# A change to a kernel

A Trainium2 kernel in raw Bass. Each change is traced through the code before it is run; then its result is given, and at the end why.

## The inputs

The reference program's inputs, by name, type and shape:

~~~text
x: float32 [4, 512, 256]
cond_1024: float32 [4, 256]
L0_cond_adaln_mamba_w: float32 [256, 768]
L0_cond_adaln_mamba_b: float32 [768]
L0_cond_adaln_mlp_w: float32 [256, 768]
L0_cond_adaln_mlp_b: float32 [768]
L0_cond_mlp_w1: float32 [256, 512]
L0_cond_mlp_w2: float32 [256, 512]
L0_cond_mlp_w3: float32 [512, 256]
L0_cond_fwd_in_w: float32 [256, 1024]
L0_cond_fwd_xproj_w: float32 [512, 640]
L0_cond_fwd_dt_bias: float32 [512]
L0_cond_fwd_A_log: float32 [512, 64]
L0_cond_fwd_D: float32 [512]
L0_cond_fwd_out_w: float32 [512, 256]
L0_cond_bwd_in_w: float32 [256, 1024]
L0_cond_bwd_xproj_w: float32 [512, 640]
L0_cond_bwd_dt_bias: float32 [512]
L0_cond_bwd_A_log: float32 [512, 64]
L0_cond_bwd_D: float32 [512]
L0_cond_bwd_out_w: float32 [512, 256]
L1_cond_mat_qkv_w: float32 [768, 256]
L1_cond_q_bias: float32 [256]
L1_cond_v_bias: float32 [256]
L1_cond_scale_mul: float32 [1, 16, 1, 1]
L1_cond_proj_w: float32 [256, 256]
L1_cond_proj_b: float32 [256]
L1_cond_ada_w: float32 [1536, 256]
L1_cond_ada_b: float32 [1536]
L1_cond_fc1_w: float32 [1024, 256]
L1_cond_fc1_b: float32 [1024]
L1_cond_fc2_w: float32 [256, 1024]
L1_cond_fc2_b: float32 [256]
~~~

## The kernel

This version passes the check below. Parts that the changes do not touch are left out, as marked.

~~~python
from contextlib import ExitStack
import concourse.bass as bass
from concourse import mybir
F32 = mybir.dt.float32
BF16 = mybir.dt.bfloat16
ALU = mybir.AluOpType
ACT = mybir.ActivationFunctionType
AX = mybir.AxisListType
P = 128
B = 4
L = 512
D = 256
DI = 512
NS = 64
HID = 512
FF = 1024
H = 16
HD = D // H
TT = L // P
KD = D // P
KI = DI // P
KH = HID // P
KF = FF // P
# ... lines 24 to 26 left out
STEPS = TT * NG
# ... lines 28 to 38 left out
PAIR = 2
PAIRS = KI // PAIR
ROWS = 4
TURNS = NS // ROWS
HALF = ROWS // 2
SLOTS = 2
BATCH_ROWS = 2 * NS
# ... lines 46 to 51 stand in the diff
INFLOW_BANKS = 2
GUEST_BANK = 2
SUM_LAG = KI + 2
# ... lines 55 to 76 left out
EPS_MAMBA = 1e-5
EPS_LN = 1e-6
EPS_NORM = 1e-12
MAX_SCALE_MUL = 4.605170185988092
SHIFT, SCALE = 0, 1
GATE_MAMBA, GATE_MLP, GAMMA1, GAMMA2 = range(4)
Q_BIAS, V_BIAS, PROJ_B, FC2_B = range(4)
# ... lines 84 to 106 left out
def build(nc, inp, out):
    ctx = ExitStack()
    with ctx:
        def sb(name, shape, dtype=F32):
            return ctx.enter_context(nc.sbuf_tensor(name, shape, dtype))
        def sem(name):
            return ctx.enter_context(nc.semaphore(name))
        ident = sb("ident", [P, P])
# ... lines 115 to 118 left out
        gate = sb("gate", [P, 4, D])
        minus_half = sb("minus_half", [P, 1])
        in_w = sb("in_w", [P, KD, 2 * DI])
        fc1_w = in_w
        xproj_w = sb("xproj_w", [P, KI, DI + 2 * NS])
        fc2_w = xproj_w[:].rearrange("p k n -> p (k n)")[:, 0:KF * D].rearrange("p (k d) -> p k d", d=D)
# ... lines 125 to 131 left out
        out_w = sb("out_w", [P, 2, KI, D])
        w3 = sb("w3", [P, KH, D])
        qkv_w = sb("qkv_w", [P, KD, 3 * D])
        row_b = sb("row_b", [P, 4, D])
# ... lines 136 to 138 left out
        proj_w = sb("proj_w", [P, KD, D])
        fc1_b = sb("fc1_b", [P, KF])
        x_in = sb("x_in", [P, TT, D])
        x_ahead = sb("x_ahead", [P, TT, D])
        stats = sb("stats", [P, TT, 6])
        mean_var = sb("mean_var", [P, TT, 2])
        var_eps = sb("var_eps", [P, TT])
        std = sb("std", [P, TT])
        rstd = sb("rstd", [P, TT])
        x_norm = sb("x_norm", [P, TT, D])
        h_ssm = sb("h_ssm", [P, KD, L])
        xs = sb("xs", [P, KI, L])
        silu_z = sb("silu_z", [P, 2, TT, DI])
        dt = sb("dt", [P, 2, KI, L])
        part = sb("part", [P, KI, L])
        dtx = part
        x_ssm, x_mlp = [part[:, 2 * i:2 * i + 2, :].rearrange("p r l -> p (r l)").rearrange("p (t d) -> p t d", d=D) for i in range(2)]
        x_att = x_ssm
# ... lines 157 to 159 left out
        inflow_tok = sb("inflow_tok", [P, SLOTS, TT - 1, DI])
        y_gated = sb("y_gated", [P, 2, KI, L])
        decay = sb("decay", [P, SLOTS * KI, L])
        states = sb("states", [P, SLOTS * KI, L])
        c_rows = sb("c_rows", [P, 2, HALF, L])
        c_spill = nc.dram_tensor("c_spill", [2 * B, TURNS, 2, HALF * L], F32).ap()
# ... lines 166 to 172 stand in the diff
        gate_all = decay[:].rearrange("p k l -> p (k l)").rearrange("p (b g d) -> p b g d", b=B, g=4)
# ... lines 174 to 179 stand in the diff
        qk_sq = state[:, :, :]
        v_ones = silu_z[:, 1, :, :].rearrange("p k (h e) -> p k h e", e=LANE)
# ... lines 182 to 191 left out
        o_rows = state[:, 0:2, :].rearrange("p r l -> p (r l)").rearrange("p (t d) -> p t d", d=D)
        o_t = state[:, 2:2 + KD, :]
        silu_a = state
        ab = after_inflow[:, 0:KH, :]
        gelu_h = y_gated[:, :, :, :].rearrange("p a k l -> p (a k) l")
        banks = [ctx.enter_context(nc.psum_tensor(f"bank{i}", [P, 512], F32))[:] for i in range(8)]
        guest = banks[GUEST_BANK:GUEST_BANK + 2]
        first_loaded = sem("first_loaded")
        ssm_loaded = sem("ssm_loaded")
        rest_loaded = sem("rest_loaded")
        x_loaded = sem("x_loaded")
        ahead_loaded = sem("ahead_loaded")
        gate_loaded = sem("gate_loaded")
        gate_spilled = sem("gate_spilled")
        fc2_loaded = sem("fc2_loaded")
# ... lines 207 to 227 left out
        ln_stat = sem("ln_stat")
        ln_aggr = sem("ln_aggr")
        ln_var = sem("ln_var")
# ... lines 231 to 250 left out
        c_loaded = [sem("c_loaded_first"), sem("c_loaded_second")]
# ... lines 252 to 260 left out
        dtx_tok_ready = sem("dtx_tok_ready")
# ... lines 262 to 265 left out
        scanned = sem("scanned")
        weighed = sem("weighed")
# ... lines 268 to 277 stand in the diff
        mlp_ready = sem("mlp_ready")
        qkv_mm = sem("qkv_mm")
        q_ready = sem("q_ready")
        k_ready = sem("k_ready")
        v_ready = sem("v_ready")
        sq_ready = sem("sq_ready")
# ... lines 284 to 304 left out
        o_t_ready = sem("o_t_ready")
        pads_zero = sem("pads_zero")
        fc1_mm = sem("fc1_mm")
        fc1_ready = sem("fc1_ready")
        FIRST = ["cond", "mod_w", "mod_b", "gate_w", "gate_b"]
        SSM = ["dt_b", "a_log", "d_skip", "out_w"]
        REST = ["w3", "qkv_w", "row_b", "scale_mul", "proj_w", "fc1_b"]
        home = dict(cond=cond[:], mod_w=mod_w, mod_b=mod_b[:], gate_w=gate_w, gate_b=gate_b, dt_b=dt_b[:], a_log=a_log[:],
                    d_skip=d_skip[:], out_w=out_w[:], w3=w3[:], qkv_w=qkv_w[:], row_b=row_b[:], scale_mul=scale_mul[:],
                    proj_w=proj_w[:], fc1_b=fc1_b[:])
        ROW_INPUTS = ("gate_b", "row_b", "scale_mul")
        def load(eng, name, signal):
            src = inp[name].partition_broadcast(P) if name in ROW_INPUTS else inp[name]
            if name == "scale_mul":
                src = inp[name][0, :].partition_broadcast(P)
            eng.dma_start(home[name], src).then_inc(signal, 16)
        RES = 4
        x_of = [x_in, x_ssm, x_mlp, x_att, x_out]
# ... lines 323 to 339 left out
        def _(sp):
# ... lines 341 to 355 left out
            def spread_rows(b, r):
                n, m, half = b * 2 + r // NS, r % NS // ROWS, r % ROWS // HALF
# ... lines 358 to 376 left out
            sp.wait_ge(b_tok_mm, 1)
            for kc in range(KI):
                load_xproj(1, kc)
            def batch(b, last):
                for r in range(0, BATCH_ROWS, HALF):
                    d, at = r // NS, r % NS
                    if at == 0:
                        sp.wait_ge(c_spilled, (b * 2 + d + 1) * 16)
                    spread_rows(b, r)
                    if d == 0 and at == 2:
                        sp.dma_start(x_in[:], x_rows[b]).then_inc(x_loaded, 16)
                    if d == 0 and at == 4 and not last:
                        sp.dma_start(x_ahead[:], x_rows[b + 1]).then_inc(ahead_loaded, 16)
# ... lines 390 to 395 stand in the diff
                        sp.wait_ge(in_mm, (b * 2 + d + 2) * 2 * KI)
                    if at in (24, 26):
                        if d == 0 and not last:
                            load_in(0, (at - 24) // HALF)
                        elif (d == 0) == last:
                            load_fc1((at - 24) // HALF)
                    if at == 54 and (d == 0 or not last):
                        sp.wait_ge(b_tok_mm, b * 2 + d + 2)
# ... lines 404 to 407 left out
                sp.wait_ge(mlp_mm, (b + 1) * 2 * KH)
                sp.dma_start(fc2_w, inp["fc2_w"]).then_inc(fc2_loaded, 16)
                if not last:
                    sp.wait_ge(lanes_turned, (b + 1) * NG)
                    sp.wait_ge(fc1_mm, (b + 1) * KF)
                    for kc in range(KD):
                        load_in(1, kc)
# ... lines 415 to 421 stand in the diff
            sp.wait_ge(out_stored, 16 * (B + 1))
        @block.gpsimd
        def _(pool):
            pool.memset(ident[:], 0.0).then_inc(ident_zero, 1)
            pool.wait_ge(ident_zero, 1)
            pool.affine_select(out=ident[:], in_=ident[:], compare_op=ALU.not_equal, fill=1.0, base=0,
# ... lines 428 to 430 left out
            for d in range(2):
                for k in range(KI):
                    pool.tensor_scalar(d_diag[:, d, k, :], ident[:], d_skip[:, d, k:k + 1], None,
                                       ALU.mult).then_inc(diag_ready, 1)
# ... lines 435 to 437 left out
            pool.sem_inc(weighed, WEIGH_CREDIT)
            def prepare(n, d, s):
                if s in DTX_AT:
                    k = DTX_AT.index(s)
                    pool.wait_ge(dt_ready, n * KI + k + 1)
                    pool.tensor_tensor(dtx[:, k, :], dt[:, d, k, :], xs[:, k, :], ALU.mult).then_inc(dtx_ready, 1)
            def look_ahead(b, s):
                if s == AHEAD_POWER_AT:
                    pool.wait_ge(ahead_var, b + 1)
                    pool.tensor_tensor(rstd[:], var_eps[:], minus_half[:].to_broadcast([P, TT]), ALU.pow).then_inc(ahead_power, 1)
# ... lines 448 to 454 stand in the diff
                    pool.tensor_tensor(pair, pair, c_row, ALU.mult).then_inc(weighed, 1)
            for s in range(NS):
                look_ahead(0, s)
            for s in range(NS):
                prepare(0, 0, s)
            def batch(b, last):
                for r in range(BATCH_ROWS):
                    d, s = r // NS, r % NS
                    weigh(b, r)
                    if d == 0 or not last:
# ... lines 465 to 480 stand in the diff
        def _(act):
            act.wait_ge(first_loaded, 16 * len(FIRST))
# ... lines 483 to 487 left out
            def ln(b, i):
                n = (b * 3 + i - 1) * TT
                def shift(t):
                    act.wait_ge(ln_turned, n + t + 1)
                    for f in range(KD):
                        act.activation(h_t[:, f, t * P:(t + 1) * P], banks[LN_BANK + t % 2][:, f * P:(f + 1) * P], ACT.Identity,
                                       bias=mod[:, i, SHIFT, f, b:b + 1], scale=mod[:, i, SCALE, f, b:b + 1]).then_inc(ln_ready, 1)
                for t in range(TT):
                    act.wait_ge(ln_var, n + t + 1)
# ... lines 497 to 503 stand in the diff
            def prepare(n, d, s):
                if s in TANH_AT:
                    m = TANH_AT.index(s)
                    if m == 0:
                        act.preload_act_table_set("exp_and_others")
                    act.wait_ge(in_mm, n * 2 * KI + m + 1)
                    if m >= KI:
                        act.wait_ge(in_ready, n * 2 * KI + m - KI + 1)
                    act.activation(part[:, m % KI, :], guest[m % 2], ACT.Tanh).then_inc(tanh_ready, 1)
                if s in DT_EXP_AT:
                    k = DT_EXP_AT.index(s)
                    if k == 0:
                        act.preload_act_table_set("natural_log_exp_and_others")
                    act.wait_ge(dt_capped, n * KI + k + 1)
                    act.activation(part[:, k, :], part[:, k, :], ACT.Exp).then_inc(dt_exp, 1)
                if s in DT_LOG_AT:
                    k = DT_LOG_AT.index(s)
                    act.wait_ge(dt_exp, n * KI + k + 1)
                    act.activation(part[:, k, :], part[:, k, :], ACT.Ln, bias=1.0).then_inc(dt_log, 1)
                if s == B_COPY_AT:
                    act.wait_ge(b_tok_mm, n + 1)
                    act.activation(b_tok[:, d, :, :].rearrange("p t s -> p (t s)"), guest[1][:, 0:TT * NS],
                                   ACT.Copy).then_inc(b_tok_ready, 1)
                if s in DTX_COPY_AT:
                    k = DTX_COPY_AT.index(s)
                    act.wait_ge(dtx_turned, n * KI + k + 1)
                    act.activation(dtx_tok[:, d, :, k * P:(k + 1) * P], guest[k % 2].rearrange("p (t c) -> p t c", c=P),
                                   ACT.Copy).then_inc(dtx_tok_ready, 1)
# ... lines 532 to 558 left out
            def batch(b, last):
                for r in range(BATCH_ROWS):
                    d, s = r // NS, r % NS
# ... lines 562 to 564 left out
                    if d == 0 or not last:
                        prepare(b * 2 + d + 1, 1 - d, s)
# ... lines 567 to 577 stand in the diff
                    act.activation(silu_a[:, m, :], banks[m], ACT.Silu).then_inc(mlp_silu, 1)
                ln(b, 2)
                def root(t):
                    act.wait_ge(norm_sq_ready, b * TT + t + 1)
# ... lines 582 to 588 stand in the diff
                for i in range(1, 2 * NG):
                    g = i // 2
                    act.wait_ge(qk_turned, b * 2 * NG + i + 1)
                    to = k_t[:, g, :] if i % 2 else q_t[:, g, :]
                    act.activation(to, banks[TURN_BANK + i % 2], ACT.Copy).then_inc(qk_t_ready, 1)
                def lanes(g):
                    act.wait_ge(pv_mm, (b * NG + g + 1) * TT)
                    act.activation(o_lanes[:, g, :], banks[7], ACT.Copy).then_inc(lanes_ready, 1)
                act.wait_ge(q_max_turned, b * NG + 1)
                act.activation(q_t[:, 0, :], banks[7], ACT.Copy).then_inc(q_max_ready, 1)
                for v in range(UNITS):
                    g, at = v // STEPS, v % STEPS
# ... lines 601 to 604 left out
                                   scale=-1.0).then_inc(probs_t_ready, 1)
                    if g and at == HG - 1:
# ... lines 607 to 617 stand in the diff
        def _(pe):
            pe.wait_ge(ident_ready, 1)
            pe.wait_ge(first_loaded, 16 * len(FIRST))
            pe.wait_ge(cond_ready, 1)
            pe.sem_inc(inflow_turned, TILE_CREDIT)
            pe.sem_inc(summed, TILE_CREDIT)
            for i in range(4):
                c = cond if i < 2 else silu_cond
                for w in range(2):
                    for f in range(KD):
                        at = ((i * 2 + w) * KD + f) * B
# ... lines 629 to 647 left out
            def ln_turn(b, i, t):
                n = (b * 3 + i - 1) * TT + t
                pe.wait_ge(ln_norm, n + 1)
                if t > 1:
                    pe.wait_ge(ln_ready, (n - 1) * KD)
                for f in range(KD):
                    last = pe.transpose(banks[LN_BANK + t % 2][:, f * P:(f + 1) * P], x_norm[:, t, f * P:(f + 1) * P], ident[:])
                last.then_inc(ln_turned, 1)
            def ln_wait(b, i, t):
                pe.wait_ge(ln_ready, ((b * 3 + i - 1) * TT + t + 1) * KD)
            def ln(b, i):
# ... lines 659 to 671 stand in the diff
                        else:
                            pe.wait_ge(dtx_tok_ready, n * KI)
                    elif kc == 0:
                        pe.wait_ge(in_ready, n * 2 * KI + m - 1)
                    if m < KI:
# ... lines 677 to 698 stand in the diff
                                    pe.wait_ge(h_low_ready, ahead)
                            elif m == 1:
                                pe.wait_ge(c_t_ready, n + 1)
                                if ahead is not None:
# ... lines 703 to 712 stand in the diff
                        pe.wait_ge(dt_ready, n * KI + KI - 1)
                    for kc in range(KI):
                        last = pe.matmul(guest[1][:, t * NS:(t + 1) * NS], xs[:, kc, t * P:(t + 1) * P],
                                         xproj_w[:, kc, DI:DI + NS], start=(kc == 0), stop=(kc == KI - 1))
# ... lines 717 to 743 left out
            def turn_inflow(b, r, k):
# ... lines 745 to 748 left out
                pe.wait_ge(scanned, row * KI + k - INFLOW_BANKS + 1 + TILE_CREDIT)
                to = banks[k % INFLOW_BANKS]
                for t in range(TT - 1):
                    pe.transpose(to[:, t * P:(t + 1) * P], inflow_tok[:, r % SLOTS, t, k * P:(k + 1) * P], ident[:])
# ... lines 753 to 759 stand in the diff
                                     ident[:], is_transpose=True, start=False, stop=True, skip_group_check=True)
                last.then_inc(summed, 1)
            def skip_term(b, d, t):
                if d == 1:
                    pe.wait_ge(y_ready, b * 2 * TT + t + 1)
# ... lines 765 to 769 left out
            def scan_row(b, r, last):
                d, s = r // NS, r % NS
                for k in range(KI):
                    turn_inflow(b, r, k)
                    back = r * KI + k - SUM_LAG
                    if s == 1:
                        if d == 1 and k == 0:
                            sum_up(b, NS - 1, 2)
                            sum_up(b, NS - 1, 3)
                        skip_term(b, d, k)
                        if k == KI - 1:
                            sum_up(b, r - 1, 0)
# ... lines 782 to 829 stand in the diff
                for m in range(KH):
                    for w in range(2):
                        for kc in range(KD):
# ... lines 833 to 847 stand in the diff
                        pe.matmul(banks[QK_BANK + t % 2], h_t[:, kc, t * P:(t + 1) * P], qkv_w[:, kc, 0:2 * D],
                                  start=(kc == 0), stop=(kc == KD - 1))
# ... lines 850 to 855 stand in the diff
                            pe.wait_ge(qk_t_ready, b * (2 * NG - 1) + 2 * (g - 1) + i)
                        for t in range(TT):
                            pe.wait_ge(qk_unit, b * TT + t + 1)
                            last = pe.transpose(banks[TURN_BANK + i][:, t * P:(t + 1) * P], qk_pad[:, t, i * NG + g, :], ident[:])
# ... lines 860 to 952 left out
                slot_free(turn_slot(PERIODS))
                turn_lanes(NG - 1, turn_bank(PERIODS))
# ... lines 955 to 976 stand in the diff
        def _(dve):
            dve.wait_ge(first_loaded, 16 * len(FIRST))
            dve.wait_ge(mod_mm, 1)
            dve.tensor_tensor(mod[:].rearrange("p i w f b -> p (i w f) b"),
                              banks[0][:, 0:16 * B].rearrange("p (g b) -> p g b", b=B),
                              mod_b[:].rearrange("p i w f -> p (i w f)").unsqueeze(2).to_broadcast([P, 16, B]),
                              ALU.add).then_inc(mod_sum, 1)
            dve.wait_ge(mod_sum, 1)
            one_plus = mod[:, :, SCALE, :, :].rearrange("p i f b -> p i (f b)")
            dve.tensor_scalar(one_plus, one_plus, 1.0, None, ALU.add).then_inc(mod_ready, 1)
            dve.wait_ge(mod_ready, 1)
            ssm_mod = mod[:, 0, :, :, :].rearrange("p w f b -> p (w f b)")
            dve.tensor_scalar(ssm_mod, ssm_mod, 0.5, None, ALU.mult).then_inc(mod_ready, 1)
            for b in range(B):
                for g in range(4):
                    u = b * 4 + g
                    dve.wait_ge(gate_mm, u + 1)
                    dve.tensor_tensor(gate_all[:, b, g, :], banks[1 + u % 4][:, 0:D], gate_b[:, g, :],
                                      ALU.add).then_inc(gate_ready, 1)
            dve.wait_ge(a_exp_done, 1)
            dve.tensor_scalar(a_neg[:], a_exp[:], -1.0, None, ALU.mult).then_inc(a_ready, 1)
            dve.wait_ge(rest_loaded, 16 * len(REST))
            dve.tensor_scalar(scale_cap[:], scale_mul[:], MAX_SCALE_MUL, None, ALU.min).then_inc(cap_ready, 1)
            dve.wait_ge(gate_ready, 4 * B)
            dve.wait_ge(mod_ready, 2)
# ... lines 1002 to 1033 stand in the diff
                    dve.wait_ge(tanh_ready, n * 2 * KI + m + 1)
                    to = xs[:, m, :] if m < KI else silu_z[:, d, m - KI, :]
                    dve.scalar_tensor_tensor(to, part[:, m % KI, :], 1.0, guest[m % 2], ALU.add, ALU.mult).then_inc(in_ready, 1)
                if s == C_COPY_AT:
                    dve.wait_ge(c_mm, n + 1)
                    dve.tensor_copy(c_t[:], guest[0][0:NS, :]).then_inc(c_t_ready, 1)
                if s in DT_CAP_AT:
                    k = DT_CAP_AT.index(s)
                    dve.wait_ge(dt_mm, n * KI + k + 1)
                    dve.tensor_scalar(part[:, k, :], guest[(k + 1) % 2], dt_b[:, d, k:k + 1], DT_CAP,
                                      ALU.add, ALU.min).then_inc(dt_capped, 1)
                if s in DT_READY_AT:
                    k = DT_READY_AT.index(s)
                    dve.wait_ge(dt_log, n * KI + k + 1)
                    dve.scalar_tensor_tensor(dt[:, d, k, :], guest[(k + 1) % 2], dt_b[:, d, k:k + 1], part[:, k, :],
                                             ALU.add, ALU.max).then_inc(dt_ready, 1)
# ... lines 1050 to 1091 left out
            def batch(b, last):
                for r in range(BATCH_ROWS):
                    d, s = r // NS, r % NS
                    scan_row(b, r, range(0, PAIR))
                    if d == 0 or not last:
# ... lines 1097 to 1100 left out
                        prepare(b * 2 + d + 1, 1 - d, s)
                    if d == 0 and not last:
                        look_ahead(b + 1, s)
# ... lines 1104 to 1122 stand in the diff
                    dve.tensor_reduce(norm_sq[:, t, :], qk_sq[:, t, :].rearrange("p (h e) -> p h e", e=HD), AX.X,
                                      ALU.add).then_inc(norm_sq_ready, 1)
                def unit(t):
# ... lines 1126 to 1130 left out
                    dve.tensor_tensor(norm_inv[:, t, :], norm_inv[:, t, :], qk_scale[:], ALU.mult).then_inc(qk_inv_ready, 1)
                    dve.wait_ge(qk_inv_ready, b * TT + t + 1)
                    pad = qk_pad[:, t, :, :].rearrange("p g (h e) -> p (g h) e", e=LANE)
                    dve.tensor_tensor(pad[:, :, 0:HD], qk[:, t, :].rearrange("p (h e) -> p h e", e=HD),
                                      norm_inv[:, t, :].unsqueeze(2).to_broadcast([P, 2 * H, HD]),
                                      ALU.mult).then_inc(qk_unit, 1)
# ... lines 1137 to 1159 left out
                def divide(g, at):
# ... lines 1161 to 1164 left out
                    dve.tensor_tensor(o_rows[:, :, g * HG * HD:(g + 1) * HG * HD].rearrange("p t (i e) -> p t i e", e=HD),
                                      o[:, :, :, 0:HD], sum_inv[:, g % 2, :, :].unsqueeze(3).to_broadcast([P, TT, HG, HD]),
                                      ALU.mult).then_inc(o_ready, 1)
                for u in range(LEAD):
                    least(u)
                for j in range(PERIODS):
# ... lines 1171 to 1175 left out
                        dve.wait_ge(q_max_turned, b * NG + g + 1)
                        dve.tensor_copy(q_t[:, g, :], turn_bank(j)).then_inc(q_max_ready, 1)
                    if j in LANES_PERIOD:
# ... lines 1179 to 1188 stand in the diff
    import numpy as np
    import concourse.bacc as bacc
# ... lines 1191 to 1238 left out
~~~

## The check

Each version is built for the chip and then run in the instruction-level simulator with its race detector on. The run must end, and the outputs must be finite and agree with the reference within bounds. A version can fail by a data race, a semaphore race, a deadlock, NaN or inf, wrong values, a read of memory that it has not written, or a refusal by the build. The simulator fills memory that was never written with NaN and refuses most reads of bytes that still belong to an earlier tile.

## Change 1, to the kernel above

~~~diff
--- before.py
+++ after.py
@@ -46,6 +46,9 @@
 TILE_CREDIT = SLOTS * KI
 WEIGH_CREDIT = HALF * PAIRS + 1
 LN_BANK = 6
+O_BANK = 4
+Y_TURN_AT = (61, 62)
+WARM = 5
 QK_BANK = 4
 TURN_BANK = 6
 LATE_TURN_AT = {1: 1, 4: 2, 7: 3}
@@ -166,7 +169,7 @@
         gate_spill = nc.dram_tensor("gate_spill", [B, 4 * D], F32).ap()
         state = states[:, 0:KI, :]
         y_tok = y_gated[:, :, :, :].rearrange("p a k l -> p a (k l)").rearrange("p a (t c) -> p a t c", c=DI)
-        y_chan = states[:, :, :].rearrange("p (a k) l -> p a k l", a=2)
+        y_chan = [part, states[:, KI:2 * KI, :]]
         mod_w = y_gated[:, :, :, :].rearrange("p a k l -> p (a k l)").rearrange("p (k i w d) -> p k i w d", k=KD, i=4, w=2)
         gate_w = state.rearrange("p k l -> p (k l)").rearrange("p (k g d) -> p k g d", k=KD, g=4)
         gate_b = c_rows[:, 0, :, :].rearrange("p a (g d) -> p (a g) d", d=D)
@@ -174,6 +177,8 @@
         b_tok = sb("b_tok", [P, 2, TT, NS])
         b_diag = sb("b_diag", [P, SLOTS, P])
         gated = x_norm
+        proj_g = x_in[:, 0:KD, :]
+        bias_g = x_in[0:1, KD:KD + 2, :]
         after_inflow = inflow_tok[:].rearrange("p a t c -> p (a t) c")
         qk = after_inflow[:, 0:TT, :]
         h_t = after_inflow[:, TT:TT + KD, :]
@@ -268,10 +273,17 @@
         summed = sem("summed")
         y_ready = sem("y_ready")
         y_turned = sem("y_turned")
-        y_chan_act = sem("y_chan_act")
-        y_chan_dve = sem("y_chan_dve")
+        y_low_ready = sem("y_low_ready")
+        y_high_ready = sem("y_high_ready")
+        y_low_turned = sem("y_low_turned")
+        weighed_last = sem("weighed_last")
         res_mm = sem("res_mm")
         res_gated = sem("res_gated")
+        res_copied = sem("res_copied")
+        w3_loaded = sem("w3_loaded")
+        w3_gated = sem("w3_gated")
+        proj_gated = sem("proj_gated")
+        fc2_gated = sem("fc2_gated")
         res_ready = sem("res_ready")
         mlp_mm = sem("mlp_mm")
         mlp_silu = sem("mlp_silu")
@@ -390,6 +402,8 @@
                     if d == 0 and at == 6:
                         sp.dma_start(gate[:].rearrange("p g d -> p (g d)"),
                                      gate_spill[b:b + 1, :].rearrange("b d -> (b d)").partition_broadcast(P)).then_inc(gate_loaded, 16)
+                    if d == 0 and at == 40 and b:
+                        load(sp, "w3", w3_loaded)
                     if at == 30 and (d == 0 or not last):
                         spill(b * 2 + d + 1)
                     if at == 24 and (d == 0 or not last):
@@ -415,7 +429,7 @@
                     sp.wait_ge(res_mm, (b + 1) * RES * TT)
                     for kc in range(KI):
                         load_xproj(1, kc)
-                sp.wait_ge(res_ready, (b + 1) * RES * TT)
+                sp.wait_ge(res_copied, (b + 1) * 3 * TT)
                 sp.dma_start(out_rows[b], x_out[:]).then_inc(out_stored, 16)
             for b in range(B):
                 batch(b, b == B - 1)
@@ -448,7 +462,7 @@
             def weigh(b, r):
                 pool.wait_ge(c_loaded[r % ROWS // HALF], (b * 2 * TURNS + r // ROWS + 1) * 16)
                 c_row = c_rows[:, r % ROWS // HALF, r % HALF, :].unsqueeze(1).to_broadcast([P, PAIR, L])
-                for h in range(PAIRS):
+                for h in range(PAIRS if r < BATCH_ROWS - 1 else PAIRS - 1):
                     at = r % SLOTS * KI + h * PAIR
                     pair = states[:, at:at + PAIR, :]
                     pool.wait_ge(scanned, (b * BATCH_ROWS + r) * KI + (h + 1) * PAIR + TILE_CREDIT)
@@ -465,16 +479,27 @@
                         prepare(b * 2 + d + 1, 1 - d, s)
                     if d == 0 and not last:
                         look_ahead(b + 1, s)
+                pool.wait_ge(weighed_last, (b + 1) * PAIR)
+                pool.sem_inc(weighed, 1)
+                pool.wait_ge(gate_loaded, (b + 1) * 16)
+                pool.wait_ge(rest_loaded, 16 * len(REST))
+                pool.wait_ge(w3_loaded, b * 16)
+                pool.tensor_tensor(w3[:], w3[:], gate[:, GATE_MLP, :].unsqueeze(1).to_broadcast([P, KH, D]),
+                                   ALU.mult).then_inc(w3_gated, 1)
                 pool.wait_ge(y_ready, (b + 1) * 2 * TT)
                 pool.memset(qk_pad[:], 0.0).then_inc(pads_zero, 1)
                 pool.wait_ge(pads_zero, b + 1)
                 key_lanes = qk_pad[:, :, NG:2 * NG, :].rearrange("p t g (h e) -> p t (g h) e", e=LANE)
                 pool.memset(key_lanes[:, :, :, HD:HD + 1], -1.0).then_inc(pads_ready, 1)
                 pool.memset(v_ones, 1.0).then_inc(ones_ready, 1)
-                for t in range(TT):
-                    pool.wait_ge(q_ready, b * TT + t + 1)
-                    pool.wait_ge(k_ready, b * TT + t + 1)
-                    pool.tensor_tensor(qk_sq[:, t, :], qk[:, t, :], qk[:, t, :], ALU.mult).then_inc(sq_ready, 1)
+                pool.wait_ge(res_ready, (b + 1) * TT)
+                pool.tensor_tensor(proj_g, proj_w[:], gate[:, GAMMA1, :].unsqueeze(1).to_broadcast([P, KD, D]),
+                                   ALU.mult).then_inc(proj_gated, 1)
+                for i, (g, bias) in enumerate([(GAMMA1, PROJ_B), (GAMMA2, FC2_B)]):
+                    pool.tensor_tensor(bias_g[:, i, :], row_b[0:1, bias, :], gate[0:1, g, :], ALU.mult).then_inc(proj_gated, 1)
+                pool.wait_ge(fc2_loaded, (b + 1) * 16)
+                pool.tensor_tensor(fc2_w, fc2_w, gate[:, GAMMA2, :].unsqueeze(1).to_broadcast([P, KF, D]),
+                                   ALU.mult).then_inc(fc2_gated, 1)
             for b in range(B):
                 batch(b, b == B - 1)
         @block.scalar
@@ -497,7 +522,12 @@
                     act.activation(std[:, t:t + 1], var_eps[:, t:t + 1], ACT.Sqrt).then_inc(ln_std, 1)
                     if t:
                         shift(t - 1)
+                        copy_rows(b, i - 1, t - 1)
                 shift(TT - 1)
+                copy_rows(b, i - 1, TT - 1)
+            def copy_rows(b, i, t):
+                if i:
+                    act.activation(x_of[i + 1][:, t, :], banks[t][:, 0:D], ACT.Copy).then_inc(res_copied, 1)
             act.wait_ge(mod_ready, 2)
             act.wait_ge(gate_ready, 4 * B)
             act.wait_ge(a_ready, 1)
@@ -567,11 +597,12 @@
                     if d == 0 and not last:
                         look_ahead(b + 1, s)
                 for k in range(KI):
-                    act.wait_ge(y_turned, b * 2 * KI + k + 1)
-                    act.activation(y_chan[:, 0, k, :], banks[k], ACT.Copy).then_inc(y_chan_act, 1)
-                for k in range(KI // 2):
-                    act.wait_ge(y_turned, b * 2 * KI + KI + k + 1)
-                    act.activation(y_chan[:, 1, k, :], banks[KI + k], ACT.Copy).then_inc(y_chan_act, 1)
+                    act.wait_ge(y_low_turned, b * KI + k + 1)
+                    act.activation(y_chan[0][:, k, :], guest[k % 2], ACT.Copy).then_inc(y_low_ready, 1)
+                for t in range(TT):
+                    act.wait_ge(y_turned, b * TT + t + 1)
+                    act.activation(y_chan[1][:, :, t * P:(t + 1) * P], banks[KI + t].rearrange("p (k c) -> p k c", c=P),
+                                   ACT.Copy).then_inc(y_high_ready, 1)
                 ln(b, 1)
                 for m in range(KH):
                     act.wait_ge(mlp_mm, (b * KH + m) * 2 + 1)
@@ -582,7 +613,9 @@
                     act.activation(norm[:, t, :], norm_sq[:, t, :], ACT.Sqrt).then_inc(norm_ready, 1)
                 for t in range(TT):
                     act.wait_ge(q_ready, b * TT + t + 1)
-                    act.activation(qk[:, t, D:2 * D], banks[QK_BANK + t % 2][:, D:2 * D], ACT.Copy).then_inc(k_ready, 1)
+                    act.activation(qk[:, t, D:2 * D], banks[QK_BANK + t % 2][:, D:2 * D], ACT.Copy)
+                    act.activation(qk_sq[:, t, D:2 * D], banks[QK_BANK + t % 2][:, D:2 * D], ACT.Square).then_inc(k_ready, 1)
+                    act.activation(qk_sq[:, t, 0:D], qk[:, t, 0:D], ACT.Square).then_inc(sq_ready, 1)
                     if t:
                         root(t - 1)
                 root(TT - 1)
@@ -607,11 +640,14 @@
                         lanes(g - 1)
                 lanes(NG - 1)
                 act.wait_ge(o_turned, b + 1)
-                act.activation(o_t[:, 1, :], banks[1], ACT.Copy).then_inc(o_t_ready, 1)
+                act.activation(o_t[:, 1, :], banks[O_BANK + 1], ACT.Copy).then_inc(o_t_ready, 1)
                 ln(b, 3)
                 for m in range(KF):
                     act.wait_ge(fc1_mm, b * KF + m + 1)
-                    act.activation(gelu_h[:, m, :], banks[m], ACT.Gelu, bias=fc1_b[:, m:m + 1]).then_inc(fc1_ready, 1)
+                    act.activation(gelu_h[:, m, :], banks[(m + KH) % KF], ACT.Gelu, bias=fc1_b[:, m:m + 1]).then_inc(fc1_ready, 1)
+                for t in range(TT):
+                    act.wait_ge(res_mm, (b * RES + 3) * TT + t + 1)
+                    copy_rows(b, 3, t)
             for b in range(B):
                 batch(b, b == B - 1)
         @block.tensor
@@ -659,13 +695,21 @@
                 for t in range(TT):
                     ln_turn(b, i, t)
                 ln_wait(b, i, TT - 1)
-            def prepare(n, d, s, ahead=None, first=False):
+            def halves(to, lhs, rhs, h, start, stop):
+                out = None
+                for half in h:
+                    c = slice(half * L // 2, (half + 1) * L // 2)
+                    out = pe.matmul(to[:, c], lhs, rhs[:, c], start=start and half == 0, stop=stop, skip_group_check=True)
+                return out
+            def prepare(n, d, s, h=(0, 1), ahead=None, first=False):
                 if s in IN_AT:
                     at = IN_AT.index(s)
                     m, kc = at // KD, at % KD
-                    if at == 0:
+                    if at == 0 and 0 in h:
                         pe.wait_ge(in_loaded, 16 * KD * (n + 1))
-                    if kc == 0 and m < 2:
+                    if 0 not in h:
+                        pass
+                    elif kc == 0 and m < 2:
                         if first:
                             pe.wait_ge(h_low_ready, 1)
                             pe.wait_ge(h_high_ready, 1)
@@ -677,22 +721,21 @@
                         lhs, rhs = in_w[:, kc, m * P:(m + 1) * P], h_ssm[:, kc, :]
                     else:
                         lhs, rhs = h_ssm[:, kc, (m - KI) * P:(m - KI + 1) * P], in_w[:, kc, DI:2 * DI]
-                    last = pe.matmul(guest[m % 2], lhs, rhs, start=(kc == 0), stop=(kc == KD - 1))
-                    if kc == KD - 1:
+                    last = halves(guest[m % 2], lhs, rhs, h, kc == 0, kc == KD - 1)
+                    if kc == KD - 1 and 1 in h:
                         last.then_inc(in_mm, 1)
                 if s in C_AT:
                     kc = C_AT.index(s)
-                    if kc == 0:
+                    if kc == 0 and 0 in h:
                         pe.wait_ge(xproj_loaded, 16 * KI * (n + 1))
                         pe.wait_ge(in_ready, n * 2 * KI + 2 * KI - 1)
-                    last = pe.matmul(guest[0][0:NS, :], xproj_w[:, kc, DI + NS:DI + 2 * NS], xs[:, kc, :],
-                                     start=(kc == 0), stop=(kc == KI - 1))
-                    if kc == KI - 1:
+                    last = halves(guest[0][0:NS, :], xproj_w[:, kc, DI + NS:DI + 2 * NS], xs[:, kc, :], h, kc == 0, kc == KI - 1)
+                    if kc == KI - 1 and 1 in h:
                         last.then_inc(c_mm, 1)
                 for m in range(KI):
                     if s in DT_AT[m]:
                         kc = DT_AT[m].index(s)
-                        if kc == 0:
+                        if kc == 0 and 0 in h:
                             if m == 0:
                                 pe.wait_ge(in_ready, (n + 1) * 2 * KI)
                                 if ahead is not None:
@@ -703,10 +746,12 @@
                                     pe.wait_ge(h_high_ready, ahead)
                             else:
                                 pe.wait_ge(dt_ready, n * KI + m - 1)
-                        last = pe.matmul(guest[(m + 1) % 2], xproj_w[:, kc, m * P:(m + 1) * P], xs[:, kc, :],
-                                         start=(kc == 0), stop=(kc == KI - 1))
-                        if kc == KI - 1:
+                        last = halves(guest[(m + 1) % 2], xproj_w[:, kc, m * P:(m + 1) * P], xs[:, kc, :], h, kc == 0,
+                                      kc == KI - 1)
+                        if kc == KI - 1 and 1 in h:
                             last.then_inc(dt_mm, 1)
+                if 0 not in h:
+                    return
                 if s in B_TOK_AT:
                     t = B_TOK_AT.index(s)
                     if t == 0:
@@ -753,7 +798,9 @@
                 pe.matmul(to[:, (TT - 1) * P:TT * P], dtx_tok[:, d, TT - 1, k * P:(k + 1) * P],
                           b_diag[:, r % SLOTS, :], start=True, stop=True).then_inc(inflow_turned, 1)
             def sum_up(b, r, k):
-                if k % PAIR == 0:
+                if r == BATCH_ROWS - 1 and k >= PAIR:
+                    pe.wait_ge(weighed_last, b * PAIR + k - PAIR + 1)
+                elif k % PAIR == 0:
                     pe.wait_ge(weighed, (b * BATCH_ROWS + r) * PAIRS + k // PAIR + 1 + WEIGH_CREDIT)
                 for t in range(TT):
                     last = pe.matmul(banks[KI + t][:, k * P:(k + 1) * P], states[:, r % SLOTS * KI + k, t * P:(t + 1) * P],
@@ -782,48 +829,70 @@
                             sum_up(b, r - 1, 1)
                     elif back >= 0:
                         sum_up(b, back // KI, back % KI)
+                    if k % 2 and (d == 0 or not last):
+                        prepare(b * 2 + d + 1, 1 - d, s, (k // 2,), b + 2 if d == 0 and not last else None)
+                    if d == 1 and s in Y_TURN_AT and k == 1:
+                        turn_low(b, Y_TURN_AT.index(s))
                     if k == 1:
-                        if d == 0 or not last:
-                            prepare(b * 2 + d + 1, 1 - d, s, b + 2 if d == 0 and not last else None)
                         if d == 0 and not last:
                             look_ahead(b + 1, s, b * 2 + 1)
-            def residual_tile(t, lhs, rhs, steps, bias=None):
-                to = banks[t][:, 0:D]
+            def turn_low(b, k):
+                if k < 2:
+                    pe.wait_ge(dtx_tok_ready, (b * 2 + (2 if b == B - 1 else 3)) * KI)
+                else:
+                    pe.wait_ge(y_low_ready, b * KI + k - 1)
+                for t in range(TT):
+                    last = pe.transpose(guest[k % 2][:, t * P:(t + 1) * P], y_tok[:, 0, t, k * P:(k + 1) * P], ident[:])
+                last.then_inc(y_low_turned, 1)
+            def project(d, t):
+                for k in range(KI):
+                    last = pe.matmul(banks[t][:, 0:D], y_chan[d][:, k, t * P:(t + 1) * P], out_w[:, d, k, :],
+                                     start=(d == 0 and k == 0), stop=(d == 1 and k == KI - 1))
+                if d == 1:
+                    last.then_inc(res_mm, 1)
+            def turn_high(b, t):
+                pe.wait_ge(y_ready, (b * 2 + 1) * TT + t + 1)
+                for k in range(KI):
+                    last = pe.transpose(banks[KI + t][:, k * P:(k + 1) * P], y_tok[:, 1, t, k * P:(k + 1) * P], ident[:])
+                last.then_inc(y_turned, 1)
+            def add_rows(t, x, bias=None):
+                pe.matmul(banks[t][:, 0:D], ident[:], x[:, t, :], start=True, stop=False)
                 if bias is not None:
-                    pe.matmul(to, ident[0:1, 0:1].to_broadcast([1, P]), row_b[0:1, bias, :], start=True, stop=False)
+                    pe.matmul(banks[t][:, 0:D], ident[0:1, 0:1].to_broadcast([1, P]), bias_g[:, bias, :], start=False, stop=False)
+            def residual_tile(t, lhs, rhs, steps):
                 for c in range(steps):
-                    last = pe.matmul(to, lhs(c, t), rhs(c), start=(c == 0 and bias is None), stop=(c == steps - 1))
+                    last = pe.matmul(banks[t][:, 0:D], lhs(c, t), rhs(c), start=False, stop=(c == steps - 1))
                 last.then_inc(res_mm, 1)
             for at in range(NS):
                 look_ahead(0, at, None)
             for at in range(NS):
                 prepare(0, 0, at, first=True)
             def batch(b, last):
-                pe.wait_ge(res_gated, b * RES * TT)
+                pe.wait_ge(res_copied, b * 3 * TT)
                 for r in range(BATCH_ROWS):
                     scan_row(b, r, last)
-                for back in range(BATCH_ROWS * KI - SUM_LAG, BATCH_ROWS * KI):
-                    sum_up(b, back // KI, back % KI)
-                pe.wait_ge(dtx_tok_ready, (b * 2 + (2 if last else 3)) * KI)
-                for d in range(2):
-                    if d == 1:
-                        pe.wait_ge(y_ready, (b * 2 + 2) * TT)
-                    for k in range(KI):
-                        for t in range(TT):
-                            last = pe.transpose(banks[d * KI + k][:, t * P:(t + 1) * P], y_tok[:, d, t, k * P:(k + 1) * P], ident[:])
-                        last.then_inc(y_turned, 1)
-                pe.wait_ge(y_chan_act, b * 6 + KI)
-                for k in range(KI):
-                    for t in range(TT):
-                        pe.matmul(banks[t][:, 0:D], y_chan[:, 0, k, t * P:(t + 1) * P], out_w[:, 0, k, :],
-                                  start=(k == 0), stop=False)
-                pe.wait_ge(y_chan_act, b * 6 + KI + KI // 2)
-                pe.wait_ge(y_chan_dve, (b + 1) * (KI // 2))
-                for t in range(TT):
-                    for k in range(KI):
-                        last = pe.matmul(banks[t][:, 0:D], y_chan[:, 1, k, t * P:(t + 1) * P], out_w[:, 1, k, :],
-                                         start=False, stop=(k == KI - 1))
-                    last.then_inc(res_mm, 1)
+                r = BATCH_ROWS - 1
+                turn_low(b, 2)
+                turn_low(b, 3)
+                sum_up(b, r - 1, 2)
+                sum_up(b, r - 1, 3)
+                pe.wait_ge(scanned, ((b + 1) * BATCH_ROWS - 1) * KI + 3 + TILE_CREDIT)
+                pe.wait_ge(y_low_ready, (b + 1) * KI)
+                project(0, 0)
+                sum_up(b, r, 0)
+                sum_up(b, r, 1)
+                sum_up(b, r, 2)
+                sum_up(b, r, 3)
+                project(0, 1)
+                turn_high(b, 0)
+                project(0, 2)
+                turn_high(b, 1)
+                project(0, 3)
+                turn_high(b, 2)
+                turn_high(b, 3)
+                for t in range(TT):
+                    pe.wait_ge(y_high_ready, b * TT + t + 1)
+                    project(1, t)
                 ln(b, 1)
                 pe.wait_ge(rest_loaded, 16 * len(REST))
                 pe.wait_ge(w12_loaded, 32 * (b + 1))
@@ -833,15 +902,19 @@
                             last = pe.matmul(banks[m + w * KH], w12[:, w, kc, m * P:(m + 1) * P], h_t[:, kc, :],
                                              start=(kc == 0), stop=(kc == KD - 1))
                         last.then_inc(mlp_mm, 1)
+                pe.wait_ge(mlp_silu, (b + 1) * KH)
+                for t in range(TT):
+                    add_rows(t, x_ssm)
                 pe.wait_ge(mlp_ready, (b + 1) * KH)
+                pe.wait_ge(w3_gated, b + 1)
                 for t in range(TT):
                     if t == TT - 1:
                         ln_turn(b, 2, 0)
                     residual_tile(t, lambda c, t: ab[:, c, t * P:(t + 1) * P], lambda c: w3[:, c, :], KH)
-                for t in range(TT):
-                    if t + 1 < TT:
-                        ln_turn(b, 2, t + 1)
+                ln_turn(b, 2, 1)
+                for t in range(TT):
                     ln_wait(b, 2, t)
+                    pe.wait_ge(res_copied, b * 3 * TT + t + 1)
                     if t > 1:
                         pe.wait_ge(k_ready, b * TT + t - 1)
                     for kc in range(KD):
@@ -850,6 +923,11 @@
                     for kc in range(KD):
                         last = pe.matmul(banks[t][:, 0:D], h_t[:, kc, t * P:(t + 1) * P], qkv_w[:, kc, 2 * D:3 * D], start=(kc == 0), stop=(kc == KD - 1))
                     last.then_inc(qkv_mm, 1)
+                    if t == 0:
+                        ln_turn(b, 2, 2)
+                        ln_turn(b, 2, 3)
+                for w in range(WARM):
+                    pe.matmul(banks[TURN_BANK + 1], ident[:], qkv_w[:, w % KD, 0:2 * D], start=True, stop=True)
                 def turn_heads(g):
                     for i in range(2):
                         if g:
@@ -955,22 +1033,29 @@
                 pe.wait_ge(o_ready, (b + 1) * NG)
                 for t in range(TT):
                     for f in range(KD):
-                        last = pe.transpose(banks[f][:, t * P:(t + 1) * P], o_rows[:, t, f * P:(f + 1) * P], ident[:])
+                        last = pe.transpose(banks[O_BANK + f][:, t * P:(t + 1) * P], o_rows[:, t, f * P:(f + 1) * P], ident[:])
                 last.then_inc(o_turned, 1)
+                pe.wait_ge(proj_gated, (b + 1) * 3)
+                for t in range(TT):
+                    add_rows(t, x_mlp, 0)
                 pe.wait_ge(o_t_ready, (b + 1) * KD)
                 for t in range(TT):
-                    residual_tile(t, lambda c, t: o_t[:, c, t * P:(t + 1) * P], lambda c: proj_w[:, c, :], KD, PROJ_B)
+                    residual_tile(t, lambda c, t: o_t[:, c, t * P:(t + 1) * P], lambda c: proj_g[:, c, :], KD)
                 ln(b, 3)
                 pe.wait_ge(fc1_loaded, 16 * KD * (b + 1))
                 for m in range(KF):
+                    if m == KH:
+                        pe.wait_ge(res_copied, (b * 3 + 2) * TT)
                     for kc in range(KD):
-                        last = pe.matmul(banks[m], fc1_w[:, kc, m * P:(m + 1) * P], h_t[:, kc, :],
+                        last = pe.matmul(banks[(m + KH) % KF], fc1_w[:, kc, m * P:(m + 1) * P], h_t[:, kc, :],
                                          start=(kc == 0), stop=(kc == KD - 1))
                     last.then_inc(fc1_mm, 1)
-                pe.wait_ge(fc1_ready, (b + 1) * KF)
-                pe.wait_ge(fc2_loaded, 16 * (b + 1))
-                for t in range(TT):
-                    residual_tile(t, lambda c, t: gelu_h[:, c, t * P:(t + 1) * P], lambda c: fc2_w[:, c, :], KF, FC2_B)
+                for t in range(TT):
+                    pe.wait_ge(fc1_ready, b * KF + KH + t + 1)
+                    add_rows(t, x_att, 1)
+                pe.wait_ge(fc2_gated, b + 1)
+                for t in range(TT):
+                    residual_tile(t, lambda c, t: gelu_h[:, c, t * P:(t + 1) * P], lambda c: fc2_w[:, c, :], KF)
             for b in range(B):
                 batch(b, b == B - 1)
         @block.vector
@@ -1002,32 +1087,42 @@
             dve.wait_ge(q_scale_ready, 1)
             dve.wait_ge(sign_ready, 1)
             dve.sem_inc(scanned, TILE_CREDIT)
-            def residual(b, i, g, t):
-                n = (b * RES + i) * TT + t
-                dve.wait_ge(res_mm, n + 1)
-                dve.tensor_tensor(gated[:, t, :], banks[t][:, 0:D], gate[:, g, :], ALU.mult).then_inc(res_gated, 1)
-                dve.wait_ge(res_gated, n + 1)
-                dve.tensor_tensor(x_of[i + 1][:, t, :], x_of[i][:, t, :], gated[:, t, :], ALU.add).then_inc(res_ready, 1)
-            def normalise(b, i, t):
+            def spread(b, i, t, eps):
+                n = (b * 3 + i) * TT + t
+                dve.wait_ge(ln_stat, n + 1)
+                dve.bn_aggr(mean_var[:, t, :], stats[:, t, :]).then_inc(ln_aggr, 1)
+                dve.wait_ge(ln_aggr, n + 1)
+                dve.tensor_scalar(var_eps[:, t:t + 1], mean_var[:, t, 1:2], eps, None, ALU.add).then_inc(ln_var, 1)
+            def normalise(b, i, t, x):
                 n = (b * 3 + i) * TT + t
                 dve.wait_ge(ln_std, n + 1)
                 dve.reciprocal(rstd[:, t:t + 1], std[:, t:t + 1]).then_inc(ln_rstd, 1)
                 dve.wait_ge(ln_rstd, n + 1)
-                dve.tensor_scalar(x_norm[:, t, :], x_of[i + 1][:, t, :], mean_var[:, t, 0:1], rstd[:, t:t + 1],
+                dve.tensor_scalar(x_norm[:, t, :], x, mean_var[:, t, 0:1], rstd[:, t:t + 1],
                                   ALU.subtract, ALU.mult).then_inc(ln_norm, 1)
-            def residual_ln(b, i, g, eps):
-                for t in range(TT):
-                    n = (b * 3 + i) * TT + t
-                    residual(b, i, g, t)
-                    dve.wait_ge(res_ready, (b * RES + i) * TT + t + 1)
-                    dve.bn_stats(stats[:, t, :], x_of[i + 1][:, t, :]).then_inc(ln_stat, 1)
+            def gated_ln(b, g, eps):
+                for t in range(TT):
+                    n = b * TT + t
+                    dve.wait_ge(res_mm, b * RES * TT + t + 1)
+                    dve.tensor_tensor(gated[:, t, :], banks[t][:, 0:D], gate[:, g, :], ALU.mult).then_inc(res_gated, 1)
                     if t:
-                        normalise(b, i, t - 1)
-                    dve.wait_ge(ln_stat, n + 1)
-                    dve.bn_aggr(mean_var[:, t, :], stats[:, t, :]).then_inc(ln_aggr, 1)
-                    dve.wait_ge(ln_aggr, n + 1)
-                    dve.tensor_scalar(var_eps[:, t:t + 1], mean_var[:, t, 1:2], eps, None, ALU.add).then_inc(ln_var, 1)
-                normalise(b, i, TT - 1)
+                        spread(b, 0, t - 1, eps)
+                    dve.wait_ge(res_gated, n + 1)
+                    dve.tensor_tensor(x_ssm[:, t, :], x_in[:, t, :], gated[:, t, :], ALU.add).then_inc(res_ready, 1)
+                    if t:
+                        normalise(b, 0, t - 1, x_ssm[:, t - 1, :])
+                    dve.wait_ge(res_ready, n + 1)
+                    dve.bn_stats(stats[:, t, :], x_ssm[:, t, :]).then_inc(ln_stat, 1)
+                spread(b, 0, TT - 1, eps)
+                normalise(b, 0, TT - 1, x_ssm[:, TT - 1, :])
+            def summed_ln(b, i, eps):
+                for t in range(TT):
+                    dve.wait_ge(res_mm, (b * RES + i) * TT + t + 1)
+                    dve.bn_stats(stats[:, t, :], banks[t][:, 0:D]).then_inc(ln_stat, 1)
+                    if t:
+                        normalise(b, i, t - 1, banks[t - 1][:, 0:D])
+                    spread(b, i, t, eps)
+                normalise(b, i, TT - 1, banks[TT - 1][:, 0:D])
             def prepare(n, d, s):
                 if s in TANH_AT:
                     m = TANH_AT.index(s)
@@ -1104,19 +1199,22 @@
                     scan_row(b, r, range(PAIR, KI))
                     if d == 1 and s == 0:
                         gate_rows(b, 0)
+                r = BATCH_ROWS - 1
+                dve.wait_ge(c_loaded[r % ROWS // HALF], (b + 1) * 2 * TURNS * 16)
+                dve.wait_ge(scanned, (b + 1) * BATCH_ROWS * KI + TILE_CREDIT)
+                for k in range(PAIR, KI):
+                    tile = states[:, r % SLOTS * KI + k, :]
+                    dve.tensor_tensor(tile, tile, c_rows[:, r % ROWS // HALF, r % HALF, :], ALU.mult).then_inc(weighed_last, 1)
                 gate_rows(b, 1)
                 dve.wait_ge(x_loaded, (b + 1) * 16)
                 dve.wait_ge(gate_loaded, (b + 1) * 16)
-                for k in range(KI // 2, KI):
-                    dve.wait_ge(y_turned, b * 2 * KI + KI + k + 1)
-                    dve.tensor_copy(y_chan[:, 1, k, :], banks[KI + k]).then_inc(y_chan_dve, 1)
-                residual_ln(b, 0, GATE_MAMBA, EPS_MAMBA)
+                gated_ln(b, GATE_MAMBA, EPS_MAMBA)
                 dve.wait_ge(out_stored, 16 * (b + 1))
                 for m in range(KH):
                     dve.wait_ge(mlp_silu, b * KH + m + 1)
                     dve.wait_ge(mlp_mm, (b * KH + m + 1) * 2)
                     dve.tensor_tensor(ab[:, m, :], banks[4 + m], silu_a[:, m, :], ALU.mult).then_inc(mlp_ready, 1)
-                residual_ln(b, 1, GATE_MLP, EPS_LN)
+                summed_ln(b, 1, EPS_LN)
                 dve.wait_ge(ones_ready, b + 1)
                 def sum_squares(t):
                     dve.wait_ge(sq_ready, b * TT + t + 1)
@@ -1179,10 +1277,8 @@
                         divide(LANES_PERIOD[j], turn_bank(j))
                 divide(NG - 1, turn_bank(PERIODS))
                 dve.wait_ge(o_turned, b + 1)
-                dve.tensor_copy(o_t[:, 0, :], banks[0]).then_inc(o_t_ready, 1)
-                residual_ln(b, 2, GAMMA1, EPS_LN)
-                for t in range(TT):
-                    residual(b, 3, GAMMA2, t)
+                dve.tensor_copy(o_t[:, 0, :], banks[O_BANK]).then_inc(o_t_ready, 1)
+                summed_ln(b, 2, EPS_LN)
             for b in range(B):
                 batch(b, b == B - 1)
 def kernel(**inputs):
~~~

### Trace

1. The diff, in order.
- Constants O_BANK=4, Y_TURN_AT=(61,62), WARM=5.
- `y_chan` becomes `part` plus states slot 1. `proj_g` and `bias_g` are views of `x_in`.
- New semaphores: y_low/y_high, weighed_last, res_copied, w3_loaded, w3/proj/fc2_gated.
- SP reloads w3 at d=0, at=40 for b>0, and the output store waits on res_copied.
- Pool leaves tiles 2,3 of row 127 to Vector, then pre-multiplies w3, proj and fc2 by the gates.
- Scalar copies the residual rows out of banks 0..3, turns y in a new layout and squares q and k.
- PE splits `prepare` matmuls into column halves, interleaves turns with projections, adds residuals through `ident`, and rotates the fc1 banks.
- Vector gets `gated_ln`, `summed_ln` and the two last weighings.

2. Does y_chan[0]=part overwrite live data? `turn_low(b,0)` waits `dtx_tok_ready` at (b*2+3)*KI, or (b*2+2)*KI for the last batch. At that count every dtx tile has been transposed and copied, so `part` and both guest banks are free. y_tok[:,0] has no wait there, but `skip_term` at d=1, s=1 already waited y_ready for all four t. Scalar writes `part` only after y_low_turned. turn_low(2) and (3) wait y_low_ready b*4+1 and b*4+2, so each guest bank is drained first. The row numbers in DTX_COPY_AT are left out, so whether 61 comes late enough is not printed.

3. Banks of `project(0,t)`. Bank 0 last held inflow tile k=2 of row 127; the wait is ((b+1)*128-1)*4+3+credit, which counts tiles 0,1,2. Bank 1 held tile 3, and project(0,1) follows sum_up(r,3), which needs weighed_last and therefore every scan. Banks 2 and 3 were guests; y_low_ready (b+1)*4 precedes them. Each is free at its first write.

4. Last row. `sum_up` k=0,1 waits weighed (b*128+127)*2+1+5; k=2 and 3 wait weighed_last b*2+1 and b*2+2. Vector waits c_loaded (b+1)*2*16*16, equal to Pool's (b*32+31+1)*16. Pool restores the missing count with `pool.sem_inc(weighed, 1)` after weighed_last, so later batches keep two counts per row, and c_rows is not released before Vector has read it.

5. Could that `sem_inc` arrive before the increment of Pool's h=0 multiply of row 127, and open the PE wait early? The PSUM page of the Trainium skill says a sequencer-only instruction waits for dispatch of earlier work, not completion. Vector's weighed_last depends on scans and c_loaded, not on Pool's multiply. Vector has tiles 2 and 3 to scan and then two 512-element multiplies; Pool has 1024 elements. The printed lines do not tie the two together. Whether this builder's sem_inc is such an instruction is not shown. The place stays open as a possible semaphore race, and the value order in a run depends on how far Pool lags.

6. y_chan[1]=states slot 1. `turn_high` follows all four sum_ups of row 127 and y_ready for t, so Scalar's write after y_turned is behind the PE reads and the Vector and Pool writes. project(1,t) waits y_high_ready b*4+t+1. x_ssm in `part` is written after res_mm, behind every project(0,*). Closed.

7. Column halves. For m=0, kc=0: half 0 at k=1 with start clears the whole bank's bits; half 1 at k=3 has start False and overwrites clear bits. For kc=1 both halves add. in_mm, c_mm and dt_mm are raised only with half 1, one per tile. Could another group start in that guest bank between k=1 and k=3? B_TOK waits dt_ready n*4+3, leaving guest[1] finished while m=3 sits in guest[0]. The look-ahead positions are left out. turn_low comes after all dtx copies. No printed line breaks it.

8. Residual through PE. add_rows(t,x_ssm) waits mlp_silu, so banks 0..3 are read out. It starts, and residual_tile adds with start False. Vector `normalise` reads bank t-1 while Scalar may copy it: copy_rows(t-1) follows shift(t-1), which waits ln_turned, which follows ln_norm for t-1. No two engines meet in that bank. The V matmul of t waits res_copied b*12+t+1.

9. LN order at i=2. PE issues ln_turn 0 before tile 3, then 1. Turns 2 and 3 come after QKV of t=0, needing ln_ready for tiles 0 and 1. k_ready of tile 0 needs Scalar to finish ln(b,2), hence turn 3, which is already issued before PE waits for k_ready at t=2. No cycle.

10. fc1 banks. m=0..3 use banks 4..7: o_t in 4,5 was read before o_t_ready, and 6,7 were drained by ln_wait. m=4..7 use 0..3 behind res_copied (b*3+2)*4. Final add_rows(t) waits fc1_ready b*8+4+t+1, the gelu that read bank t; at t=3 all gelu rows exist. Scalar's last copy waits res_mm (b*4+3)*4+t+1. Counts per batch are res_mm 16 and res_copied 12, matching the SP wait.

11. Gated weights. w3 is multiplied in place once per batch and reloaded for b>0, with Pool waiting w3_loaded b*16 and PE waiting w3_gated. The reload follows SP's res_copied wait, behind old PE reads. proj_g and bias_g are written after res_ready (b+1)*4, when x_in has been consumed; proj_gated counts 3. x_in is reloaded in the next batch only after the store's wait. fc2_w follows fc2_loaded and precedes fc2_gated. Gate folding is algebraically the same, including both biases.

12. Squares. Scalar's k Copy carries no increment, but the k_ready and sq_ready increments come from later Scalar instructions; the PSUM page states ScalarE's queue is strict FIFO. Square of q waits q_ready. Both qk_sq halves precede sq_ready, so `sum_squares` is covered. The WARM matmuls write bank 7 after ln_wait of tile 3 and before turn_heads overwrites it.

13. Weighing. The riskiest new access is the reuse of `part` and the guest banks for y, closed by the dtx_tok_ready and y_low_ready waits. The one unclosed place is step 5's plain sem_inc, possible rather than certain. Everything else counts out, so a pass is the likelier forecast, with a semaphore race as the main alternative.

Verdict before the run: it passes the check (chance of passing: 64 in 100).

### Result

The version failed with a semaphore race.

~~~text
SemaphoreRace: Pool (I-1416) increments semaphore 169:weighed from 260 to 261 and is not ordered after PE (I-17432)'s wait for it >= 259, which can be met by Pool (I-1411) (incremented it to 259) and also by this update: on hardware the wait may pass after either.
~~~

## Trying a fix

Step 5 found it: I-1416 is the `pool.sem_inc(weighed, 1)`. The wait named is one earlier, `sum_up(0, 126, 2)`: 126*2+1+1+5 = 259, met by I-1411. Pool must first wait for its own count of 260, keeping the increment behind Vector's weighing.

~~~diff
--- before.py
+++ after.py
@@ -481,4 +481,5 @@
                         look_ahead(b + 1, s)
                 pool.wait_ge(weighed_last, (b + 1) * PAIR)
+                pool.wait_ge(weighed, (b + 1) * BATCH_ROWS * PAIRS - 1 + WEIGH_CREDIT)
                 pool.sem_inc(weighed, 1)
                 pool.wait_ge(gate_loaded, (b + 1) * 16)
~~~

In batch 0 the new wait is for 256-1+5 = 260, and each batch adds 256. The plain increment then follows every multiply counted by the waits for 259 and 260, so it can stand in for neither. Pool waits only on its own issued work, so no deadlock cycle arises. The left-out waits on `weighed` and later phases hidden by the early stop remain the risk; the printed counts agree, so a pass is likely. Chance of passing: 80 in 100.

The patched version passed the check.

The run confirms that the added wait removes the reported race and that no second fault was hidden behind it in the simulator; the patched version was not run on a chip. It cures the fault: the increment keeps its count and its purpose, and only its order changes. Pool's later work, beginning with the `w3` multiply, is now issued only after its own last weighing has completed. The new wait could equally stand before the one on `weighed_last`.

## Why change 1 failed

An increment that a wait did not count is safe when it is ordered after the wait, or after the increments that the wait counted. The bare increment had neither order. Before the change every count in a row came from `.then_inc(weighed, 1)` on a Pool multiply, so it followed the earlier ones.

The Trainium skill's PSUM page gives the reason on a chip: semaphore ops run on the sequencer, which waits for dispatch, not completion. A chip could let PE read unweighed states, depending on how far Pool lags. Such damage was not run.

The trace in hindsight. Step 5 found the line and the mechanism, then left it open: "Whether this builder's sem_inc is such an instruction is not shown". The PSUM page it cited lists "sem ops" among sequencer-only instructions, which settles that doubt.

It looked only at row 127's h=0 multiply, whose wait is 260. With row 126's second multiply also unfinished, the count is 258, and the bare increment makes 259. Recounting the tail's `sum_up(b, r - 1, 2)` would have shown this second exposed wait.

Step 13 then treated an unordered increment as "possible rather than certain". The check has a race detector, so a missing order is enough.

To carry over. When compute work moves to another engine and a bare `sem_inc` makes up the missing count, check, for each wait that does not count it, that the increment is ordered after that wait or after the increments which that wait counted. A wait on the other engine's semaphore does not by itself give that order, so test every outstanding threshold, not just the last.
